# Transformer block with latent, self and cross attention plus expert layers

A Trainium2 kernel in raw Bass, and a series of changes to it. Each change is traced through the code, then its result is given.

`program` runs a chain of stages over token rows held in `core.x`; each stage opens an `nc.Block` with one instruction stream per engine, ordered only by counted semaphores. In `latent_stage` SP loads `w_raw` for each of eight head pairs, Pool splits it into high and low parts in one of two `w[k]` slots, and PE projects keys, values and queries into the single PSUM bank `proj`. Activation copies the keys to `k_raw` and the values to `vals`, DVE rotates the keys and splits keys and queries, and the sixteen score, exponential, clip and value steps of one pair overlap the projections of the next. `experts_stage` uses the same two-slot scheme: SP loads `gu_raw` and `down_raw`, Pool splits them into `gu[k]` and `down[k]`, PE multiplies, and DVE adds each expert's weighted rows to `h`. Waits grow with the pair or expert index, so one semaphore serves every iteration.

## The inputs

The reference program's inputs, by name, type and shape:

~~~text
x: float32 [2, 512, 256]
ctx_1024: float32 [2, 1024, 256]
g_xattn: float32 [2]
g_ffn: float32 [2]
L0_xattn_cos: float32 [1024, 32]
L0_xattn_sin: float32 [1024, 32]
L0_xattn_ln_lat_g: float32 [256]
L0_xattn_ln_lat_b: float32 [256]
L0_xattn_ln_ctx_g: float32 [256]
L0_xattn_ln_ctx_b: float32 [256]
L0_xattn_Wq: float32 [256, 1024]
L0_xattn_Wkv: float32 [256, 2048]
L0_xattn_Wo: float32 [1024, 256]
L0_xattn_bo: float32 [256]
L0_ffn_wq: float32 [256, 256]
L0_ffn_wk: float32 [256, 256]
L0_ffn_wv: float32 [256, 256]
L0_ffn_wo: float32 [256, 256]
L0_ffn_w_router: float32 [256, 8]
L0_ffn_wg: float32 [8, 256, 704]
L0_ffn_wu: float32 [8, 256, 704]
L0_ffn_wd: float32 [8, 704, 256]
L0_ffn_g1: float32 [256]
L0_ffn_g2: float32 [256]
L1_xattn_Wq: float32 [256, 256]
L1_xattn_bq: float32 [256]
L1_xattn_Wk: float32 [256, 256]
L1_xattn_bk: float32 [256]
L1_xattn_Wv: float32 [256, 256]
L1_xattn_bv: float32 [256]
L1_ffn_wg: float32 [256, 8]
L1_ffn_W: float32 [8, 256, 256]
L1_ffn_b: float32 [8, 256]
~~~

## The kernel

This version passes the check below. Parts that the changes do not touch are left out, as marked.

~~~python
import concourse.bass as bass
from concourse import mybir
from contextlib import ExitStack
FP32 = mybir.dt.float32
F32R = mybir.dt.float32r
BF16 = mybir.dt.bfloat16
U32 = mybir.dt.uint32
ALU = mybir.AluOpType
ACT = mybir.ActivationFunctionType
AX = mybir.AxisListType
P = 128
BATCH, SEQ, CTX, DIM = 2, 512, 1024, 256
TOK = BATCH * SEQ
CTOK = BATCH * CTX
NT, NCT = TOK // P, CTOK // P
KC = DIM // P
HALF = 512
LAT_HEADS, LAT_D = 16, 64
PAIRS = LAT_HEADS // 2
CLIP = 11.0
GROUPS, GH, HD = 4, 4, 16
HPAD = 32
EXPERTS, HIDDEN = 8, 704
CAPACITY = TOK // EXPERTS
FULL_CHUNKS = HIDDEN // P
REST = HIDDEN - FULL_CHUNKS * P
HCHUNKS = FULL_CHUNKS + 1
C_IDENT, C_SELDEN, C_TRI, C_SELPAIR, C_MASK, C_SUMS, C_IOTA = 0, 128, 256, 384, 512, 516, 580
C_CAUSQ, C_CAUSK, C_COS, C_SIN, C_END = 588, 716, 844, 908, 972
class Core:
    def __init__(self, nc, ctx):
        self.nc, self.sems = nc, []
        self.x = ctx.enter_context(nc.sbuf_tensor("x_rows", [P, NT, DIM], FP32))
        self.const = ctx.enter_context(nc.sbuf_tensor("const", [P, C_END], FP32))
        self.const_bf = ctx.enter_context(nc.sbuf_tensor("const_bf", [P, 4, P], BF16))
        self.par = ctx.enter_context(nc.sbuf_tensor("params", [P, 12], FP32))
        self.gates = ctx.enter_context(nc.sbuf_tensor("gates", [P, 4], FP32))
        self.eps = ctx.enter_context(nc.sbuf_tensor("eps", [P, 2], FP32))
# ... lines 39 to 41 left out
    def sem(self, name):
        self.sems.append(self.nc.alloc_semaphore(name=name))
        return self.sems[-1]
    def release(self):
        self.nc.clear_and_free_semaphores(self.sems)
        self.nc.all_engine_barrier()
        self.sems = []
# ... lines 49 to 52 left out
def load_stage(nc, core, x, const, par, gates):
    loaded, made, tanhed = core.sem("par_loaded"), core.sem("eps_made"), core.sem("gates_tanh")
    copied = core.sem("const_copied")
    with nc.Block() as block:
        @block.sync
        def _(sp):
            sp.dma_start(core.gates[:, :], gates.partition_broadcast(P)).then_inc(loaded, 16)
            sp.dma_start(core.const[:, :], const).then_inc(loaded, 16)
            sp.dma_start(core.par[:, :], par).then_inc(loaded, 16)
            sp.dma_start(core.x[:, :, :], x.rearrange("(t p) d -> p t d", p=P)).then_inc(loaded, 16)
            sp.wait_ge(loaded, 64)
        @block.gpsimd
        def _(pool):
            nc.gpsimd.memset(core.eps[:, 0:1], 1e-5).then_inc(made, 1)
            nc.gpsimd.memset(core.eps[:, 1:2], 1e-6).then_inc(made, 1)
            nc.gpsimd.memset(core.ones_bf, 1.0).then_inc(made, 1)
            pool.wait_ge(made, 3)
        @block.scalar
        def _(act):
            act.wait_ge(loaded, 64)
            nc.scalar.activation(core.gates[:, :], core.gates[:, :], ACT.Tanh).then_inc(tanhed, 1)
            act.wait_ge(tanhed, 1)
        @block.vector
        def _(dve):
            dve.wait_ge(loaded, 64)
            for dst, c in ((core.ident_bf, C_IDENT), (core.causq_bf, C_CAUSQ), (core.causk_bf, C_CAUSK)):
                nc.vector.tensor_copy(dst, core.const[:, c:c + P]).then_inc(copied, 1)
            dve.wait_ge(copied, 3)
def norm_stage(nc, core, tag, src, n, norms, gain, bias, hi, lo, keep=None, dram=None):
    with ExitStack() as ctx:
        def sb(name, shape, dt=FP32):
            return ctx.enter_context(nc.sbuf_tensor(f"{tag}_{name}", shape, dt))
# ... lines 85 to 90 left out
        banks = [ctx.enter_context(nc.psum_tensor(f"{tag}_bank{i}", [P, HALF], FP32)) for i in range(2)]
# ... lines 92 to 96 left out
        K = len(norms)
        with nc.Block() as block:
            if dram is not None:
                @block.sync
                def _(sp):
                    sp.dma_start(src[:, :, :], dram.rearrange("(t p) d -> p t d", p=P)).then_inc(loaded, 16)
            @block.vector
            def _(dve):
                if dram is not None:
                    dve.wait_ge(loaded, 16)
                for k, (kind, _eps) in enumerate(norms):
# ... lines 108 to 110 left out
                    for t in range(n):
                        nc.vector.bn_stats(stats[:, t, :], rows[:, t, :]).then_inc(stats_done, 1)
                    dve.wait_ge(stats_done, (k + 1) * n)
                    for t in range(n):
# ... lines 115 to 140 left out
            def _(pe):
                for j, (q, c) in enumerate(blocks):
                    pe.wait_ge(normed, (K - 1) * n + 4 * (q + 1))
                    if j >= 2:
                        pe.wait_ge(evacuated, j - 1)
                    for i in range(4):
                        last = nc.tensor.transpose(banks[j % 2][:, i * P:(i + 1) * P],
                                                   z[-1][:, 4 * q + i, c * P:(c + 1) * P], core.ident)
                    last.then_inc(turned, 1)
            @block.scalar
            def _(act):
                for k, (_kind, eps) in enumerate(norms):
                    act.wait_ge(var_ready, k + 1)
                    nc.scalar.activation(std[:, :], msq[:, :], ACT.Sqrt, bias=core.eps[:, eps:eps + 1]).then_inc(std_ready, 1)
                for j, (q, c) in enumerate(blocks):
                    act.wait_ge(turned, j + 1)
                    if j >= 2:
                        act.wait_ge(lo_done, j - 1)
                    scale = gain[:, c:c + 1] if gain is not None else 1.0
                    off = bias[:, c:c + 1] if bias is not None else 0.0
                    nc.scalar.activation(whole[:, j % 2, :], banks[j % 2][:, :], ACT.Identity, bias=off,
                                         scale=scale).then_inc(evacuated, 1)
def latent_stage(nc, core, lat, cn, w_dram, rope_dram, attn):
    W = 3 * P
    STEPS = BATCH * (CTX // P)
    KVB = NCT // 2
    E_LO, E_HI = float(2.718281828459045 ** -CLIP), float(2.718281828459045 ** CLIP)
    with ExitStack() as ctx:
        def sb(name, shape, dt=FP32):
            return ctx.enter_context(nc.sbuf_tensor(f"lat_{name}", shape, dt))
        def ps(name, shape):
            return ctx.enter_context(nc.psum_tensor(f"lat_{name}", shape, FP32))
        w_raw = sb("w_raw", [P, KC, W])
        w = [[sb(f"w{k}{s}", [P, KC, W], F32R) for s in ("hi", "lo")] for k in range(2)]
        kt = [[sb(f"kt{k}{s}", [P, CTOK], F32R) for s in ("hi", "lo")] for k in range(2)]
        qt = [[sb(f"qt{k}{s}", [P, TOK], F32R) for s in ("hi", "lo")] for k in range(2)]
        vals = [sb(f"v{k}", [P, NCT, P]) for k in range(2)]
        k_raw = sb("k_raw", [P, 2, 2, P])
        keys = sb("keys", [P, KVB, 2, P])
        rot_a, rot_b = sb("rot_a", [P, 2, P]), sb("rot_b", [P, 2, P])
        rope = sb("rope", [P, CTX // P, 3, 32])
        probs = sb("probs", [P, 4, 2, HALF])
        sums, inv = sb("sums", [32, HALF]), sb("inv", [P, HALF])
        scores = [ps(f"scores{i}", [P, 2, HALF]) for i in range(2)]
        outs, den, proj, turn = ps("outs", [P, HALF]), ps("den", [32, HALF]), ps("proj", [P, HALF]), ps("turn", [P, HALF])
        sum_cols = core.const[:, C_SUMS:C_SUMS + 64].rearrange("p (h m) -> p h m", h=2)
        sel_pair = core.const[0:32, C_SELPAIR:C_SELPAIR + P]
        names = ("w_loaded w_hi w_lo kv_full q_full rot_mul rope_made k_out keys_made v_made turned kt_hi kt_made qt_hi qt_made "
                 "scored exped clipped pv_done raw_done bc_full inv_q bc_done negsin").split()
        s = {n: core.sem(f"lat_{n}") for n in names}
        def pairs(eng, first, pair, end):
            first()
            pair(0, 0)
            with eng.Fori(0, (PAIRS - 2) // 2) as i:
# ... lines 195 to 198 left out
        with nc.Block() as block:
            @block.sync
            def _(sp):
                sp.dma_start(rope[:, :, 0, :], rope_dram[0]).then_inc(s["rope_made"], 16)
                sp.dma_start(rope[:, :, 2, :], rope_dram[1]).then_inc(s["rope_made"], 16)
                sp.dma_start(w_raw[:, :, :], w_dram[0]).then_inc(s["w_loaded"], 16)
                with sp.Fori(1, PAIRS) as p:
                    sp.wait_ge(s["w_lo"], p)
                    sp.dma_start(w_raw[:, :, :], w_dram[bass.ts(p, 1)].rearrange("a p k n -> p (a k) n")).then_inc(s["w_loaded"], 16)
            @block.gpsimd
            def _(pool):
                def split(p, k):
                    pool.wait_ge(s["w_loaded"], p * 16 + 16)
                    nc.gpsimd.tensor_copy(w[k][0][:, :, :], w_raw[:, :, :]).then_inc(s["w_hi"], 1)
                    pool.wait_ge(s["w_hi"], p + 1)
                    nc.gpsimd.tensor_tensor(w[k][1][:, :, :], w_raw[:, :, :], w[k][0][:, :, :].bitcast(FP32),
                                            ALU.subtract).then_inc(s["w_lo"], 1)
                for p in range(PAIRS):
                    if p >= 2:
                        pool.wait_ge(s["q_full"], (p - 1) * 2)
                    split(p, p % 2)
            @block.tensor
            def _(pe):
                def score(p, k, n):
                    if n == 0:
                        pe.wait_ge(s["kt_made"], p * 4 + 4)
                        pe.wait_ge(s["qt_made"], p * 2 + 2)
                    if not (isinstance(p, int) and 16 * p + n < 2):
                        pe.wait_ge(s["exped"], p * STEPS + (n - 1))
# ... lines 228 to 234 left out
                def values(p, k, n):
                    b, c = divmod(n, STEPS // 2)
                    if n == 0:
                        pe.wait_ge(s["v_made"], p * KVB + KVB)
                    if c == 0:
                        pe.wait_ge(s["raw_done"], p * 4 + 2 * b)
# ... lines 241 to 248 left out
                    last.then_inc(s["pv_done"], 1)
                def project_kv(p, k, j):
                    if j == 0:
                        pe.wait_ge(s["w_lo"], p + 1)
                        pe.wait_ge(s["qt_made"], p * 2)
                    else:
                        pe.wait_ge(s["v_made"], p * KVB + j)
                    for i in range(2):
                        rows = slice((2 * j + i) * P, (2 * j + i + 1) * P)
                        for c in range(KC):
                            last = products(nc, proj[:, i * 256:(i + 1) * 256], [x[:, c, rows] for x in cn],
                                            [x[:, c, P:3 * P] for x in w[k]], c == 0, c == KC - 1)
                    last.then_inc(s["kv_full"], 1)
                def project_q(p, k, b):
                    if b == 0:
                        pe.wait_ge(s["v_made"], p * KVB + KVB)
                    else:
                        pe.wait_ge(s["qt_made"], p * 2 + 1)
                    for c in range(KC):
                        last = products(nc, proj[:, :], [x[:, c, 0:P] for x in w[k]],
                                        [x[:, c, b * SEQ:(b + 1) * SEQ] for x in lat], c == 0, c == KC - 1)
                    last.then_inc(s["q_full"], 1)
                def turn_keys(p, i):
                    if i:
                        pe.wait_ge(s["kt_made"], p * 4 + i)
                    elif not isinstance(p, int) or p >= 1:
                        pe.wait_ge(s["bc_done"], p * 2 - 2)
                    pe.wait_ge(s["keys_made"], p * KVB + (2 * i + 2))
                    for j in range(4):
                        last = nc.tensor.transpose(turn[:, j * P:(j + 1) * P], keys[:, 2 * i + j // 2, j % 2, :], core.ident)
                    last.then_inc(s["turned"], 1)
                def spread_sums(p, b):
                    if b:
                        pe.wait_ge(s["bc_done"], p * 2 + 1)
                    elif not isinstance(p, int) or p < PAIRS - 1:
                        pe.wait_ge(s["kt_made"], p * 4 + 8)
                    else:
                        pe.wait_ge(s["bc_done"], p * 2)
                    pe.wait_ge(s["raw_done"], p * 4 + (2 * b + 2))
                    nc.tensor.matmul(turn[:, :], sel_pair, sums[:, :], start=True, stop=True).then_inc(s["bc_full"], 1)
                def first():
                    for j in range(KVB):
# ... lines 291 to 296 left out
                def pair(p, k):
                    ahead = not (isinstance(p, int) and p == PAIRS - 1)
                    for n in range(STEPS):
                        if n + 1 < STEPS:
                            score(p, k, n + 1)
                        elif ahead:
                            score(p + 1, 1 - k, 0)
                        if ahead and n < KVB:
                            project_kv(p + 1, 1 - k, n)
                        if n == 1 and not (isinstance(p, int) and p == 0):
                            spread_sums(p - 1, 1)
                        if ahead and 6 <= n < 10:
                            turn_keys(p + 1, n - 6)
                        if ahead and n in (8, 9):
                            project_q(p + 1, 1 - k, n - 8)
                        if n == 10:
                            spread_sums(p, 0)
                        values(p, k, n)
# ... lines 315 to 318 left out
            def _(act):
                def exp(p, n):
                    act.wait_ge(s["scored"], p * STEPS + (n + 1))
                    if not (isinstance(p, int) and 16 * p + n < 4):
                        act.wait_ge(s["pv_done"], p * STEPS + (n - 3))
                    nc.scalar.activation(probs[:, n % 4, :, :], scores[n % 2][:, :, :], ACT.Exp,
                                         scale=LAT_D ** -0.5).then_inc(s["exped"], 1)
                def values_out(p, k, j):
                    act.wait_ge(s["kv_full"], p * KVB + (j + 1))
                    if not (isinstance(p, int) and p * KVB + j < 2):
                        act.wait_ge(s["keys_made"], p * KVB + (j - 1))
                    both = proj[:, :].rearrange("p (t n) -> p t n", t=2)
                    nc.scalar.copy(k_raw[:, j % 2, :, :], both[:, :, 0:P]).then_inc(s["k_out"], 1)
                    nc.scalar.copy(vals[k][:, 2 * j:2 * j + 2, :], both[:, :, P:2 * P]).then_inc(s["v_made"], 1)
                def raw_out(p, b):
                    act.wait_ge(s["pv_done"], p * STEPS + 8 * (b + 1))
                    nc.scalar.copy(attn[:, bass.ts(p, 1), b * SEQ:(b + 1) * SEQ], outs[:, :].unsqueeze(1)).then_inc(s["raw_done"], 1)
                    nc.scalar.copy(sums[:, :], den[:, :]).then_inc(s["raw_done"], 1)
                def first():
                    for j in range(KVB):
                        values_out(0, 0, j)
                def pair(p, k):
                    ahead = not (isinstance(p, int) and p == PAIRS - 1)
                    for n in range(STEPS):
                        exp(p, n)
                        if n == 0 and not (isinstance(p, int) and p == 0):
                            raw_out(p - 1, 1)
                        if ahead and n < KVB:
                            values_out(p + 1, 1 - k, n)
                        if n == 8:
                            raw_out(p, 0)
                def end():
                    raw_out(PAIRS - 1, 1)
                pairs(act, first, pair, end)
            @block.vector
            def _(dve):
                def clip(p, n):
                    dve.wait_ge(s["exped"], p * STEPS + (n + 1))
                    nc.vector.tensor_scalar(probs[:, n % 4, :, :], probs[:, n % 4, :, :], E_HI, E_LO,
                                            ALU.min, ALU.max).then_inc(s["clipped"], 1)
                def rotate(p, j):
                    t = (2 * j) % (CTX // P)
                    dve.wait_ge(s["k_out"], p * KVB + (j + 1))
                    ps_k = k_raw[:, j % 2, :, :]
                    if not (isinstance(p, int) and p * KVB + j == 0):
                        dve.wait_ge(s["keys_made"], p * KVB + j)
                    nc.vector.tensor_tensor(rot_a[:, :, :].rearrange("p t (g d) -> p t g d", d=32),
                                            ps_k.rearrange("p t (g d) -> p t g d", d=32),
                                            rope[:, t:t + 2, 0, :].unsqueeze(2).to_broadcast([P, 2, 4, 32]),
                                            ALU.mult).then_inc(s["rot_mul"], 1)
                    for half in range(2):
                        dst = rot_b[:, :, :].rearrange("p t (g a d) -> p t g a d", a=2, d=32)[:, :, :, half, :]
                        src = ps_k.rearrange("p t (g a d) -> p t g a d", a=2, d=32)[:, :, :, 1 - half, :]
                        nc.vector.tensor_tensor(dst, src, rope[:, t:t + 2, 1 + half, :].unsqueeze(2).to_broadcast([P, 2, 2, 32]),
                                                ALU.mult).then_inc(s["rot_mul"], 1)
                    dve.wait_ge(s["rot_mul"], p * (3 * KVB) + 3 * (j + 1))
                    nc.vector.tensor_tensor(keys[:, j, :, :], rot_a[:, :, :], rot_b[:, :, :], ALU.add).then_inc(s["keys_made"], 1)
                def split_keys(p, k, i):
                    cols = slice(i * HALF, (i + 1) * HALF)
                    dve.wait_ge(s["turned"], p * 4 + (i + 1))
                    nc.vector.tensor_copy(kt[k][0][:, cols], turn[:, :]).then_inc(s["kt_hi"], 1)
                    dve.wait_ge(s["kt_hi"], p * 4 + (i + 1))
                    nc.vector.tensor_tensor(kt[k][1][:, cols], turn[:, :], kt[k][0][:, cols].bitcast(FP32),
                                            ALU.subtract).then_inc(s["kt_made"], 1)
                def split_queries(p, k, b):
                    cols = slice(b * SEQ, (b + 1) * SEQ)
                    dve.wait_ge(s["q_full"], p * 2 + (b + 1))
                    nc.vector.tensor_copy(qt[k][0][:, cols], proj[:, :]).then_inc(s["qt_hi"], 1)
                    dve.wait_ge(s["qt_hi"], p * 2 + (b + 1))
                    nc.vector.tensor_tensor(qt[k][1][:, cols], proj[:, :], qt[k][0][:, cols].bitcast(FP32),
                                            ALU.subtract).then_inc(s["qt_made"], 1)
                def normalise(p, b, q):
                    cols = slice(q * P, (q + 1) * P)
# ... lines 392 to 398 left out
                def first():
                    dve.wait_ge(s["rope_made"], 32)
                    nc.vector.tensor_scalar(rope[:, :, 1, :], rope[:, :, 2, :], -1.0, None, ALU.mult).then_inc(s["negsin"], 1)
                    dve.wait_ge(s["negsin"], 1)
# ... lines 403 to 408 left out
                def pair(p, k):
                    ahead = not (isinstance(p, int) and p == PAIRS - 1)
                    for n in range(STEPS):
                        clip(p, n)
                        if ahead and n < KVB:
                            rotate(p + 1, n)
                        if 1 <= n < 5 and not (isinstance(p, int) and p == 0):
                            normalise(p - 1, 1, n - 1)
                        if ahead and 6 <= n < 10:
                            split_keys(p + 1, 1 - k, n - 6)
                        if ahead and n in (8, 9):
                            split_queries(p + 1, 1 - k, n - 8)
                        if 11 <= n < 15:
                            normalise(p, 0, n - 11)
# ... lines 423 to 426 left out
def add_projected(nc, core, tag, attn, w_dram, n_chunks, base, out, bias_dram=None, gate=None):
    with ExitStack() as ctx:
        w = ctx.enter_context(nc.sbuf_tensor(f"{tag}_w", [P, n_chunks, DIM], FP32))
        bias = ctx.enter_context(nc.sbuf_tensor(f"{tag}_bias", [P, DIM], FP32))
        tmp = ctx.enter_context(nc.sbuf_tensor(f"{tag}_tmp", [P, NT, DIM], FP32))
        banks = [ctx.enter_context(nc.psum_tensor(f"{tag}_bank{i}", [P, DIM], FP32)) for i in range(2)]
        w_loaded, full, biased, added = (core.sem(f"{tag}_{n}") for n in ("w_loaded", "full", "biased", "added"))
        with nc.Block() as block:
            @block.sync
            def _(sp):
                sp.dma_start(w[:, :, :], w_dram).then_inc(w_loaded, 16)
                if bias_dram is not None:
                    sp.dma_start(bias[:, :], bias_dram.partition_broadcast(P)).then_inc(w_loaded, 16)
            @block.tensor
            def _(pe):
                pe.wait_ge(w_loaded, 32 if bias_dram is not None else 16)
                for t in range(NT):
                    if t >= 2:
                        pe.wait_ge(biased if bias_dram is not None else added, t - 1)
                    for c in range(n_chunks):
                        last = nc.tensor.matmul(banks[t % 2][:, :], attn[:, c, t * P:(t + 1) * P], w[:, c, :],
                                                start=c == 0, stop=c == n_chunks - 1)
                    last.then_inc(full, 1)
            @block.vector
            def _(dve):
                if bias_dram is not None:
                    dve.wait_ge(w_loaded, 32)
                for t in range(NT):
                    dve.wait_ge(full, t + 1)
                    if bias_dram is None:
                        nc.vector.tensor_tensor(out[:, t, :], banks[t % 2][:, :], base[:, t, :], ALU.add).then_inc(added, 1)
                    else:
                        nc.vector.tensor_tensor(tmp[:, t, :], banks[t % 2][:, :], bias[:, :], ALU.add).then_inc(biased, 1)
                        dve.wait_ge(biased, t + 1)
                        nc.vector.scalar_tensor_tensor(out[:, t, :], tmp[:, t, :], gate, base[:, t, :],
                                                       ALU.mult, ALU.add).then_inc(added, 1)
                dve.wait_ge(added, NT)
def small_attention(nc, core, tag, qsrc, ksrc, wq, wkv, causal, attn, rope_tab=None, bias_dram=None):
# ... lines 465 to 467 left out
    KB = nkt // 4
    QB = NT // 4
    NPROJ = QB + KB
    UNITS = NT * GH
    STEPS = BATCH * per_b * 2
    SCALE = HD ** -0.5
    with ExitStack() as ctx:
        def sb(name, shape, dt=FP32):
            return ctx.enter_context(nc.sbuf_tensor(f"{tag}_{name}", shape, dt))
        def ps(name, shape):
            return ctx.enter_context(nc.psum_tensor(f"{tag}_{name}", shape, FP32))
# ... lines 479 to 497 left out
            def _(sp):
                if bias_dram is not None:
                    sp.dma_start(bias[:, :, :], bias_dram.partition_broadcast(P)).then_inc(s["bias_loaded"], 16)
            @block.gpsimd
            def _(pool):
                for buf in (qp, kp, vp):
                    nc.gpsimd.memset(buf[:, :, :, HD:HPAD], 0.0).then_inc(s["preset"], 1)
                pool.wait_ge(s["preset"], 3)
                for buf in (kp, vp):
                    nc.gpsimd.memset(buf[:, :, :, HD:HD + 1], 1.0).then_inc(s["preset"], 1)
# ... lines 508 to 710 left out
def add_heads(nc, core, attn, gate):
    with ExitStack() as ctx:
        banks = [ctx.enter_context(nc.psum_tensor(f"heads_bank{i}", [P, P], FP32)) for i in range(2)]
        turned, added = core.sem("heads_turned"), core.sem("heads_added")
        with nc.Block() as block:
            @block.tensor
            def _(pe):
                for u in range(NT * GROUPS):
                    t, g = divmod(u, GROUPS)
                    if u >= 2:
                        pe.wait_ge(added, u - 1)
                    nc.tensor.transpose(banks[u % 2][:, :], attn[:, g, t * P:(t + 1) * P], core.ident).then_inc(turned, 1)
            @block.vector
            def _(dve):
                for u in range(NT * GROUPS):
                    t, g = divmod(u, GROUPS)
                    dve.wait_ge(turned, u + 1)
                    part = core.x[:, t, g * 64:(g + 1) * 64].rearrange("p (h d) -> p h d", d=HD)
                    nc.vector.scalar_tensor_tensor(part, banks[u % 2][:, :].rearrange("p (h d) -> p h d", d=HPAD)[:, :, 0:HD],
                                                   gate, part, ALU.mult, ALU.add).then_inc(added, 1)
                dve.wait_ge(added, NT * GROUPS)
class Chain:
    def __init__(self, eng, sem):
        self.eng, self.sem, self.n = eng, sem, 0
    def then(self, instruction):
        instruction.then_inc(self.sem, 1)
        self.n += 1
        self.eng.wait_ge(self.sem, self.n)
def router_probs(nc, core, dve, chain, logits_full, e_ready, exp_done, bank, buf, small):
    def wide(v):
# ... lines 741 to 749 left out
def route_stage(nc, core, tokens, w_dram, combine):
    with ExitStack() as ctx:
        def sb(name, shape, dt=FP32):
            return ctx.enter_context(nc.sbuf_tensor(f"route_{name}", shape, dt))
# ... lines 754 to 757 left out
        bank = ctx.enter_context(nc.psum_tensor("route_bank", [P, HALF], FP32))
# ... lines 759 to 761 left out
        with nc.Block() as block:
            @block.sync
            def _(sp):
                sp.dma_start(w[0][:, :, :], w_dram).then_inc(w_loaded, 16)
            @block.tensor
            def _(pe):
                pe.wait_ge(w_split, 2)
                for t in range(NT):
                    for c in range(KC):
                        last = products(nc, bank[:, t * EXPERTS:(t + 1) * EXPERTS], [x[:, c, t * P:(t + 1) * P] for x in tokens],
                                        [x[:, c, :] for x in w[1:]], c == 0, c == KC - 1)
                last.then_inc(full, 1)
            @block.scalar
            def _(act):
                act.wait_ge(e_ready, 1)
                nc.scalar.activation(probs[:, :, :], probs[:, :, :], ACT.Exp).then_inc(exp_done, 1)
            @block.vector
            def _(dve):
                chain = Chain(dve, steps)
                dve.wait_ge(w_loaded, 16)
                nc.vector.tensor_copy(w[1][:, :, :], w[0][:, :, :]).then_inc(w_split, 1)
                dve.wait_ge(w_split, 1)
# ... lines 784 to 799 left out
def experts_stage(nc, core, tokens, combine, h, gu_dram, down_dram):
    GU = 2 * HIDDEN
    with ExitStack() as ctx:
        def sb(name, shape, dt=FP32):
            return ctx.enter_context(nc.sbuf_tensor(f"moe_{name}", shape, dt))
# ... lines 805 to 810 left out
        gbank = [ctx.enter_context(nc.psum_tensor(f"moe_g{i}", [P, HALF], FP32)) for i in range(2)]
        ubank = [ctx.enter_context(nc.psum_tensor(f"moe_u{i}", [P, HALF], FP32)) for i in range(2)]
        ybank = [ctx.enter_context(nc.psum_tensor(f"moe_y{i}", [P, DIM], FP32)) for i in range(2)]
        names = "loaded hi lo units silus wholes hid_hi hid_lo y_full y_added".split()
        s = {n: core.sem(f"moe_{n}") for n in names}
        HC = BATCH * HCHUNKS
        def rows_of(c):
            return slice(0, P) if c < FULL_CHUNKS else slice(P - REST, P)
        with nc.Block() as block:
            @block.sync
            def _(sp):
                with sp.Fori(0, EXPERTS) as e:
                    sp.wait_ge(s["lo"], e * 2)
                    sp.dma_start(gu_raw[:, :, :], gu_dram[bass.ts(e, 1)].rearrange("a p k n -> p (a k) n")).then_inc(s["loaded"], 16)
                    sp.dma_start(down_raw[:, :, :], down_dram[bass.ts(e, 1)].rearrange("a p k n -> p (a k) n")).then_inc(s["loaded"], 16)
            @block.gpsimd
            def _(pool):
                def split(e, k, prev):
                    pool.wait_ge(s["loaded"], e * 32 + 32)
                    if prev:
                        pool.wait_ge(s["y_full"], e * NT - NT)
                    nc.gpsimd.tensor_copy(gu[k][0][:, :, :], gu_raw[:, :, :]).then_inc(s["hi"], 1)
                    nc.gpsimd.tensor_copy(down[k][0][:, :, :], down_raw[:, :, :]).then_inc(s["hi"], 1)
                    pool.wait_ge(s["hi"], e * 2 + 2)
                    nc.gpsimd.tensor_tensor(gu[k][1][:, :, :], gu_raw[:, :, :], gu[k][0][:, :, :].bitcast(FP32),
                                            ALU.subtract).then_inc(s["lo"], 1)
                    nc.gpsimd.tensor_tensor(down[k][1][:, :, :], down_raw[:, :, :], down[k][0][:, :, :].bitcast(FP32),
                                            ALU.subtract).then_inc(s["lo"], 1)
                for e in range(EXPERTS):
                    split(e, e % 2, e >= 2)
            @block.tensor
            def _(pe):
                with pe.Fori(0, EXPERTS // 2) as i:
                    for k in range(2):
                        e = i * 2 + k
                        pe.wait_ge(s["lo"], e * 2 + 2)
# ... lines 847 to 873 left out
            def _(act):
                with act.Fori(0, EXPERTS) as e:
                    for u in range(HC):
                        c = u % HCHUNKS
                        act.wait_ge(s["units"], e * HC + (u + 1))
                        if u >= 2:
                            act.wait_ge(s["wholes"], e * HC + (u - 1))
                        else:
                            act.wait_ge(s["wholes"], e * HC)
                        src = gbank[u % 2][:, :] if c < FULL_CHUNKS else gbank[u % 2][0:REST, :]
                        nc.scalar.activation(silu[rows_of(c), u % 2, :], src, ACT.Silu).then_inc(s["silus"], 1)
                        act.wait_ge(s["wholes"], e * HC + (u + 1))
                        if c == 0 and u:
                            act.wait_ge(s["y_full"], e * NT + 4)
                        elif c == 0:
                            act.wait_ge(s["y_full"], e * NT)
                        nc.scalar.copy(hid[0][rows_of(c), c, :], whole[rows_of(c), u % 2, :]).then_inc(s["hid_hi"], 1)
            @block.vector
            def _(dve):
                with dve.Fori(0, EXPERTS) as e:
                    for n in range(BATCH):
                        for c in range(HCHUNKS):
                            u = n * HCHUNKS + c
                            rows = rows_of(c)
                            dve.wait_ge(s["silus"], e * HC + (u + 1))
                            if u >= 2:
                                dve.wait_ge(s["hid_lo"], e * HC + (u - 1))
                            else:
                                dve.wait_ge(s["hid_lo"], e * HC)
                            up = (ubank if c < FULL_CHUNKS else gbank)[u % 2][rows, :]
                            nc.vector.tensor_tensor(whole[rows, u % 2, :], up, silu[rows, u % 2, :], ALU.mult).then_inc(s["wholes"], 1)
                            dve.wait_ge(s["hid_hi"], e * HC + (u + 1))
                            nc.vector.tensor_tensor(hid[1][rows, c, :], whole[rows, u % 2, :], hid[0][rows, c, :].bitcast(FP32),
                                                    ALU.subtract).then_inc(s["hid_lo"], 1)
                        for t in range(4):
                            y = n * 4 + t
                            dve.wait_ge(s["y_full"], e * NT + (y + 1))
                            nc.vector.scalar_tensor_tensor(h[:, y, :], ybank[y % 2][:, :], combine[:, y, bass.ts(e, 1)], h[:, y, :],
                                                           ALU.mult, ALU.add).then_inc(s["y_added"], 1)
                dve.wait_ge(s["y_added"], EXPERTS * NT)
# ... lines 914 to 917 left out
        def _(dve):
            nc.vector.scalar_tensor_tensor(core.x[:, :, :].rearrange("p t d -> p (t d)"), h[:, :, :].rearrange("p t d -> p (t d)"),
                                           gate, core.x[:, :, :].rearrange("p t d -> p (t d)"), ALU.mult, ALU.add).then_inc(added, 1)
            dve.wait_ge(added, 1)
def switch_stage(nc, core, tokens, wr_dram, w_dram, bias_dram, gate, out):
    with ExitStack() as ctx:
        def sb(name, shape, dt=FP32):
            return ctx.enter_context(nc.sbuf_tensor(f"switch_{name}", shape, dt))
# ... lines 926 to 934 left out
        bank = ctx.enter_context(nc.psum_tensor("switch_bank", [P, HALF], FP32))
        locs = ctx.enter_context(nc.psum_tensor("switch_locs", [P, HALF], FP32))
        turn = ctx.enter_context(nc.psum_tensor("switch_turn", [EXPERTS, 2, HALF], FP32))
        acc = [ctx.enter_context(nc.psum_tensor(f"switch_acc{i}", [P, HALF], FP32)) for i in range(4)]
# ... lines 939 to 941 left out
        UNITS = 1 + EXPERTS // 2
        with nc.Block() as block:
            @block.sync
            def _(sp):
                sp.dma_start(wr[0][:, :, :], wr_dram).then_inc(s["loaded"], 16)
                sp.dma_start(w[0][:, :, :, :], w_dram).then_inc(s["loaded"], 16)
                sp.dma_start(bias[:, :], bias_dram).then_inc(s["loaded"], 16)
                for t in range(NT):
                    sp.wait_ge(s["y_done"], (t + 1) * (UNITS + 1))
                    sp.dma_start(out[t * P:(t + 1) * P, :], core.x[:, t, :]).then_inc(s["stored"], 16)
                sp.wait_ge(s["stored"], NT * 16)
            @block.gpsimd
            def _(pool):
                pool.wait_ge(s["loaded"], 48)
                nc.gpsimd.tensor_copy(w[1][:, :, :, :], w[0][:, :, :, :]).then_inc(s["w_hi"], 1)
                pool.wait_ge(s["w_hi"], 1)
                nc.gpsimd.tensor_tensor(w[2][:, :, :, :], w[0][:, :, :, :], w[1][:, :, :, :].bitcast(FP32),
                                        ALU.subtract).then_inc(s["w_lo"], 1)
            @block.tensor
            def _(pe):
# ... lines 962 to 974 left out
                for t in range(NT):
                    last = nc.tensor.transpose(turn[:, t // 4, (t % 4) * P:(t % 4 + 1) * P], kept[:, t, :], core.ident)
                last.then_inc(s["turned"], 1)
                pe.wait_ge(s["turned_out"], 1)
                pe.wait_ge(s["w_lo"], 1)
                for u in range(NT * UNITS):
                    t, i = divmod(u, UNITS)
# ... lines 982 to 991 left out
            def _(act):
                act.wait_ge(s["e_ready"], 1)
                nc.scalar.activation(probs[:, :, :], probs[:, :, :], ACT.Exp).then_inc(s["exp_done"], 1)
                act.wait_ge(s["turned"], 1)
                nc.scalar.copy(weights_t[:, :], turn[:, :, :].rearrange("p a n -> p (a n)")).then_inc(s["turned_out"], 1)
            @block.vector
            def _(dve):
# ... lines 999 to 1038 left out
def split_stage(nc, core, tag, jobs):
    with ExitStack() as ctx:
        raw = [ctx.enter_context(nc.sbuf_tensor(f"{tag}_raw{i}", list(hi.shape), FP32)) for i, (_d, hi, _l) in enumerate(jobs)]
        loaded = [core.sem(f"{tag}_loaded{i}") for i in range(len(jobs))]
        hi_done, lo_done = core.sem(f"{tag}_hi"), core.sem(f"{tag}_lo")
        with nc.Block() as block:
            @block.sync
            def _(sp):
                for i, (dram, _hi, _lo) in enumerate(jobs):
                    sp.dma_start(raw[i][:, :, :], dram).then_inc(loaded[i], 16)
            @block.scalar
            def _(act):
                for i, (_dram, hi, _lo) in enumerate(jobs):
                    act.wait_ge(loaded[i], 16)
                    nc.scalar.copy(hi[:, :, :], raw[i][:, :, :]).then_inc(hi_done, 1)
            @block.vector
            def _(dve):
                for i, (_dram, hi, lo) in enumerate(jobs):
                    dve.wait_ge(hi_done, i + 1)
                    nc.vector.tensor_tensor(lo[:, :, :], raw[i][:, :, :], hi[:, :, :].bitcast(FP32), ALU.subtract).then_inc(lo_done, 1)
                dve.wait_ge(lo_done, len(jobs))
def program(nc, a, out):
    with ExitStack() as ctx:
        core = Core(nc, ctx)
        par, gates = core.par, core.gates
        load_stage(nc, core, a["x"], a["const"], a["par"], a["gates"])
        def pair(stack, name, cols):
            return [stack.enter_context(nc.sbuf_tensor(f"{name}_{x}", [P, KC, cols], F32R)) for x in ("hi", "lo")]
        with ExitStack() as st:
            attn = st.enter_context(nc.sbuf_tensor("lat_attn", [P, PAIRS, TOK], FP32))
            with ExitStack() as src:
                lat, cn = pair(src, "lat", TOK), pair(src, "cn", CTOK)
                norm_stage(nc, core, "nc", None, NCT, [("ln", 0)], par[:, 4:6], par[:, 6:8], *cn, dram=a["ctx"])
                norm_stage(nc, core, "nl", core.x, NT, [("ln", 0), ("ln", 0)], par[:, 0:2], par[:, 2:4], *lat)
                latent_stage(nc, core, lat, cn, a["lat_w"], a["lat_rope"], attn)
            add_projected(nc, core, "lo", attn, a["lat_wo"], PAIRS, core.x, core.x, a["lat_bo"], gates[:, 0:1])
        core.release()
        with ExitStack() as st:
            h = st.enter_context(nc.sbuf_tensor("ffn_h", [P, NT, DIM], FP32))
            attn = st.enter_context(nc.sbuf_tensor("self_attn", [P, GROUPS, TOK], FP32))
            with ExitStack() as src:
                r = pair(src, "r1", TOK)
                norm_stage(nc, core, "n1", core.x, NT, [("ln", 0), ("rms", 1)], par[:, 8:10], None, *r, keep=h)
                wq, wkv = pair(src, "sq", GROUPS * 64), pair(src, "skv", GROUPS * 128)
                split_stage(nc, core, "s1", [(a["self_wq"], *wq), (a["self_wkv"], *wkv)])
                rope = [core.const[:, c:c + 64].rearrange("p (t d) -> p t d", d=HD) for c in (C_COS, C_SIN)]
                small_attention(nc, core, "self", r, r, wq, wkv, True, attn, rope_tab=rope)
            add_projected(nc, core, "so", attn, a["self_wo"], GROUPS, h, h)
            core.release()
            with ExitStack() as src:
                r = pair(src, "r2", TOK)
                combine = src.enter_context(nc.sbuf_tensor("combine", [P, NT, EXPERTS], FP32))
                norm_stage(nc, core, "n2", h, NT, [("rms", 1)], par[:, 10:12], None, *r)
                route_stage(nc, core, r, a["route_w"], combine)
                experts_stage(nc, core, r, combine, h, a["moe_gu"], a["moe_down"])
            gated_add(nc, core, "moe_add", h, gates[:, 2:3])
        core.release()
        with ExitStack() as st:
            attn = st.enter_context(nc.sbuf_tensor("ctx_attn", [P, GROUPS, TOK], FP32))
            r, c = pair(st, "r3", TOK), pair(st, "ctx", CTOK)
            wq, wkv = pair(st, "cq", GROUPS * 64), pair(st, "ckv", GROUPS * 128)
            norm_stage(nc, core, "n3", core.x, NT, [("ln", 0)], None, None, *r)
            split_stage(nc, core, "s3", [(a["ctx_wq"], *wq), (a["ctx_wkv"], *wkv), (a["ctx_t"], *c)])
            small_attention(nc, core, "cross", r, c, wq, wkv, False, attn, bias_dram=a["ctx_bias"])
            add_heads(nc, core, attn, gates[:, 1:2])
        core.release()
        with ExitStack() as st:
            r = pair(st, "r4", TOK)
            norm_stage(nc, core, "n4", core.x, NT, [("ln", 0)], None, None, *r)
            switch_stage(nc, core, r, a["sw_router"], a["sw_w"], a["sw_b"], gates[:, 3:4], out)
def constants():
    import numpy as np
    c = np.zeros((P, C_END), np.float32)
    r = np.arange(P)
    c[:, C_IDENT:C_IDENT + P] = np.eye(P)
    c[:, C_SELDEN:C_SELDEN + P] = r[:, None] == HPAD * (r[None, :] // HPAD) + HD
    c[:, C_TRI:C_TRI + P] = r[:, None] < r[None, :]
# ... lines 1116 to 1165 left out
def kernel(**inputs):
# ... lines 1167 to 1172 left out
    for name, a in layouts(inputs).items():
        arrays[f"in_{name}"] = a
        args[name] = nc.dram_tensor(f"in_{name}", a.shape, _mybir.dt.from_np(a.dtype), kind="ExternalInput").ap()
    out = nc.dram_tensor("out_0", (TOK, DIM), _mybir.dt.float32, kind="ExternalOutput").ap()
# ... lines 1177 to 1180 left out
~~~

## The check

Each version is built for the chip and then run in the instruction-level simulator with its race detector on. The run must end, and the outputs must be finite and agree with the reference within bounds. A version can fail by a data race (a PSUM bank conflict among them), a semaphore race, a deadlock, NaN or inf, wrong values, a read of memory that it has not written, or a refusal by the build. The simulator fills memory that was never written with NaN and refuses most reads of bytes that still belong to an earlier tile.

## Change 1, to the kernel above

~~~diff
--- before.py
+++ after.py
@@ -836,8 +836,11 @@
                                             ALU.subtract).then_inc(s["lo"], 1)
                     nc.gpsimd.tensor_tensor(down[k][1][:, :, :], down_raw[:, :, :], down[k][0][:, :, :].bitcast(FP32),
                                             ALU.subtract).then_inc(s["lo"], 1)
-                for e in range(EXPERTS):
-                    split(e, e % 2, e >= 2)
+                split(0, 0, False)
+                split(1, 1, False)
+                with pool.Fori(1, EXPERTS // 2) as i:
+                    split(i * 2, 0, True)
+                    split(i * 2 + 1, 1, True)
             @block.tensor
             def _(pe):
                 with pe.Fori(0, EXPERTS // 2) as i:
@@ -1057,7 +1060,7 @@
                     dve.wait_ge(hi_done, i + 1)
                     nc.vector.tensor_tensor(lo[:, :, :], raw[i][:, :, :], hi[:, :, :].bitcast(FP32), ALU.subtract).then_inc(lo_done, 1)
                 dve.wait_ge(lo_done, len(jobs))
-def program(nc, a, out):
+def program(nc, a, out, until=99):
     with ExitStack() as ctx:
         core = Core(nc, ctx)
         par, gates = core.par, core.gates
@@ -1073,6 +1076,8 @@
                 latent_stage(nc, core, lat, cn, a["lat_w"], a["lat_rope"], attn)
             add_projected(nc, core, "lo", attn, a["lat_wo"], PAIRS, core.x, core.x, a["lat_bo"], gates[:, 0:1])
         core.release()
+        if until < 2:
+            return store(nc, core, out)
         with ExitStack() as st:
             h = st.enter_context(nc.sbuf_tensor("ffn_h", [P, NT, DIM], FP32))
             attn = st.enter_context(nc.sbuf_tensor("self_attn", [P, GROUPS, TOK], FP32))
@@ -1085,6 +1090,8 @@
                 small_attention(nc, core, "self", r, r, wq, wkv, True, attn, rope_tab=rope)
             add_projected(nc, core, "so", attn, a["self_wo"], GROUPS, h, h)
             core.release()
+            if until < 3:
+                return store(nc, core, out, h)
             with ExitStack() as src:
                 r = pair(src, "r2", TOK)
                 combine = src.enter_context(nc.sbuf_tensor("combine", [P, NT, EXPERTS], FP32))
@@ -1093,6 +1100,8 @@
                 experts_stage(nc, core, r, combine, h, a["moe_gu"], a["moe_down"])
             gated_add(nc, core, "moe_add", h, gates[:, 2:3])
         core.release()
+        if until < 4:
+            return store(nc, core, out)
         with ExitStack() as st:
             attn = st.enter_context(nc.sbuf_tensor("ctx_attn", [P, GROUPS, TOK], FP32))
             r, c = pair(st, "r3", TOK), pair(st, "ctx", CTOK)
@@ -1102,10 +1111,20 @@
             small_attention(nc, core, "cross", r, c, wq, wkv, False, attn, bias_dram=a["ctx_bias"])
             add_heads(nc, core, attn, gates[:, 1:2])
         core.release()
+        if until < 5:
+            return store(nc, core, out)
         with ExitStack() as st:
             r = pair(st, "r4", TOK)
             norm_stage(nc, core, "n4", core.x, NT, [("ln", 0)], None, None, *r)
             switch_stage(nc, core, r, a["sw_router"], a["sw_w"], a["sw_b"], gates[:, 3:4], out)
+def store(nc, core, out, rows=None):
+    rows = core.x if rows is None else rows
+    stored = core.sem("stored")
+    with nc.Block() as block:
+        @block.sync
+        def _(sp):
+            sp.dma_start(out.rearrange("(t p) d -> p t d", p=P), rows[:, :, :]).then_inc(stored, 16)
+            sp.wait_ge(stored, 16)
 def constants():
     import numpy as np
     c = np.zeros((P, C_END), np.float32)
~~~

The change rolls the Pool engine's loop over `split` in `experts_stage` into two peeled calls and a `Fori`, and adds an `until` argument and a `store` helper to `program`. Two things are to be checked: whether the rolled `split` calls wait on the same `loaded`, `hi` and `y_full` counts for every expert, and whether the default `until` leaves the emitted stages as they were.

`pool.Fori(1, EXPERTS // 2)` runs i = 1, 2, 3, so its two calls take e = 2 to 7 in slots 0 and 1, which is e % 2, with `prev` true; the peeled calls supply e = 0 and 1 with `prev` false. SP adds 32 to `loaded` per expert and the wait is `e * 32 + 32`, from 32 to 256. The two copies of each `split` bring `hi` to `e * 2 + 2` ahead of its wait. The `y_full` wait, `e * NT - NT`, runs from 8 to 48: eight row blocks for every expert through e - 2, the previous user of the slot. The slot index is a Python constant and the register enters only wait values, so every expert has its proper counts.

`program` took three parameters, `nc, a, out`, and the diff edits no caller, so `until` is 99. The tests `until < 2` to `until < 5` are Python comparisons at build time and all are false. No `return store(...)` is taken, `store` allocates no semaphore, and the stages follow in the same order through `switch_stage`.

Verdict: it passes the check.

Result: the version passed the check.

## Change 2, on top of change 1

~~~diff
--- before.py
+++ after.py
@@ -213,10 +213,12 @@
                     pool.wait_ge(s["w_hi"], p + 1)
                     nc.gpsimd.tensor_tensor(w[k][1][:, :, :], w_raw[:, :, :], w[k][0][:, :, :].bitcast(FP32),
                                             ALU.subtract).then_inc(s["w_lo"], 1)
-                for p in range(PAIRS):
-                    if p >= 2:
-                        pool.wait_ge(s["q_full"], (p - 1) * 2)
-                    split(p, p % 2)
+                split(0, 0)
+                split(1, 1)
+                with pool.Fori(0, (PAIRS - 2) // 2) as i:
+                    for k in range(2):
+                        pool.wait_ge(s["q_full"], i * 4 + 2 * k + 2)
+                        split(i * 2 + (2 + k), k)
             @block.tensor
             def _(pe):
                 def score(p, k, n):
@@ -836,11 +838,8 @@
                                             ALU.subtract).then_inc(s["lo"], 1)
                     nc.gpsimd.tensor_tensor(down[k][1][:, :, :], down_raw[:, :, :], down[k][0][:, :, :].bitcast(FP32),
                                             ALU.subtract).then_inc(s["lo"], 1)
-                split(0, 0, False)
-                split(1, 1, False)
-                with pool.Fori(1, EXPERTS // 2) as i:
-                    split(i * 2, 0, True)
-                    split(i * 2 + 1, 1, True)
+                for e in range(EXPERTS):
+                    split(e, e % 2, e >= 2)
             @block.tensor
             def _(pe):
                 with pe.Fori(0, EXPERTS // 2) as i:
~~~

The change rolls the weight split in `latent_stage` into two peeled calls and a `pool.Fori`, and returns the split in `experts_stage` to a Python loop. Two things are to be checked: whether each `q_full` wait in the loop covers the last read of the `w[k]` about to be overwritten, and whether the unrolled `split` calls keep the `loaded`, `hi` and `y_full` counts for every expert.

`pool.Fori(0, (PAIRS - 2) // 2)` runs i = 0, 1, 2, and with k = 0, 1 the pair is p = 2i + 2 + k, from 2 to 7, in slot p % 2. The wait `i * 4 + 2 * k + 2` takes the values 2, 4, 6, 8, 10, 12, which is 2(p - 1). `project_q` raises `q_full` twice per pair, so the count includes both projections of pair p - 2, the slot's previous user. Its `project_kv` reads came earlier: `project_q` first waits for `v_made` at `p * KVB + KVB`, and every `v_made` copy waits for its `kv_full`. The Trainium skill's page "TensorE: Matmul & The Clock Gate" says matmuls complete in program order, so the increment on `last` covers its whole group. The slot is free.

In `experts_stage`, `range(EXPERTS)` gives e = 0 to 7, slot e % 2, `prev` from e = 2. Two loads per expert add 32 to `loaded`, against `e * 32 + 32`; two copies bring `hi` to `e * 2 + 2`; `y_full` at `e * NT - NT`, 8 to 48, is the total through expert e - 2. All three counts fit.

Verdict: it passes the check.

Result: the version passed the check.

## Change 3, on top of change 2

~~~diff
--- before.py
+++ after.py
@@ -175,7 +175,6 @@
         kt = [[sb(f"kt{k}{s}", [P, CTOK], F32R) for s in ("hi", "lo")] for k in range(2)]
         qt = [[sb(f"qt{k}{s}", [P, TOK], F32R) for s in ("hi", "lo")] for k in range(2)]
         vals = [sb(f"v{k}", [P, NCT, P]) for k in range(2)]
-        k_raw = sb("k_raw", [P, 2, 2, P])
         keys = sb("keys", [P, KVB, 2, P])
         rot_a, rot_b = sb("rot_a", [P, 2, P]), sb("rot_b", [P, 2, P])
         rope = sb("rope", [P, CTX // P, 3, 32])
@@ -185,7 +184,7 @@
         outs, den, proj, turn = ps("outs", [P, HALF]), ps("den", [32, HALF]), ps("proj", [P, HALF]), ps("turn", [P, HALF])
         sum_cols = core.const[:, C_SUMS:C_SUMS + 64].rearrange("p (h m) -> p h m", h=2)
         sel_pair = core.const[0:32, C_SELPAIR:C_SELPAIR + P]
-        names = ("w_loaded w_hi w_lo kv_full q_full rot_mul rope_made k_out keys_made v_made turned kt_hi kt_made qt_hi qt_made "
+        names = ("w_loaded w_hi w_lo kv_full q_full rot_mul rope_made keys_made v_made turned kt_hi kt_made qt_hi qt_made "
                  "scored exped clipped pv_done raw_done bc_full inv_q bc_done negsin").split()
         s = {n: core.sem(f"lat_{n}") for n in names}
         def pairs(eng, first, pair, end):
@@ -254,6 +253,7 @@
                         pe.wait_ge(s["w_lo"], p + 1)
                         pe.wait_ge(s["qt_made"], p * 2)
                     else:
+                        pe.wait_ge(s["keys_made"], p * KVB + j)
                         pe.wait_ge(s["v_made"], p * KVB + j)
                     for i in range(2):
                         rows = slice((2 * j + i) * P, (2 * j + i + 1) * P)
@@ -263,6 +263,7 @@
                     last.then_inc(s["kv_full"], 1)
                 def project_q(p, k, b):
                     if b == 0:
+                        pe.wait_ge(s["keys_made"], p * KVB + KVB)
                         pe.wait_ge(s["v_made"], p * KVB + KVB)
                     else:
                         pe.wait_ge(s["qt_made"], p * 2 + 1)
@@ -327,11 +328,8 @@
                                          scale=LAT_D ** -0.5).then_inc(s["exped"], 1)
                 def values_out(p, k, j):
                     act.wait_ge(s["kv_full"], p * KVB + (j + 1))
-                    if not (isinstance(p, int) and p * KVB + j < 2):
-                        act.wait_ge(s["keys_made"], p * KVB + (j - 1))
-                    both = proj[:, :].rearrange("p (t n) -> p t n", t=2)
-                    nc.scalar.copy(k_raw[:, j % 2, :, :], both[:, :, 0:P]).then_inc(s["k_out"], 1)
-                    nc.scalar.copy(vals[k][:, 2 * j:2 * j + 2, :], both[:, :, P:2 * P]).then_inc(s["v_made"], 1)
+                    nc.scalar.copy(vals[k][:, 2 * j:2 * j + 2, :],
+                                   proj[:, :].rearrange("p (t n) -> p t n", t=2)[:, :, P:2 * P]).then_inc(s["v_made"], 1)
                 def raw_out(p, b):
                     act.wait_ge(s["pv_done"], p * STEPS + 8 * (b + 1))
                     nc.scalar.copy(attn[:, bass.ts(p, 1), b * SEQ:(b + 1) * SEQ], outs[:, :].unsqueeze(1)).then_inc(s["raw_done"], 1)
@@ -360,8 +358,8 @@
                                             ALU.min, ALU.max).then_inc(s["clipped"], 1)
                 def rotate(p, j):
                     t = (2 * j) % (CTX // P)
-                    dve.wait_ge(s["k_out"], p * KVB + (j + 1))
-                    ps_k = k_raw[:, j % 2, :, :]
+                    dve.wait_ge(s["kv_full"], p * KVB + (j + 1))
+                    ps_k = proj[:, :].rearrange("p (t n) -> p t n", t=2)[:, :, 0:P]
                     if not (isinstance(p, int) and p * KVB + j == 0):
                         dve.wait_ge(s["keys_made"], p * KVB + j)
                     nc.vector.tensor_tensor(rot_a[:, :, :].rearrange("p t (g d) -> p t g d", d=32),
@@ -838,8 +836,11 @@
                                             ALU.subtract).then_inc(s["lo"], 1)
                     nc.gpsimd.tensor_tensor(down[k][1][:, :, :], down_raw[:, :, :], down[k][0][:, :, :].bitcast(FP32),
                                             ALU.subtract).then_inc(s["lo"], 1)
-                for e in range(EXPERTS):
-                    split(e, e % 2, e >= 2)
+                split(0, 0, False)
+                split(1, 1, False)
+                with pool.Fori(1, EXPERTS // 2) as i:
+                    split(i * 2, 0, True)
+                    split(i * 2 + 1, 1, True)
             @block.tensor
             def _(pe):
                 with pe.Fori(0, EXPERTS // 2) as i:
~~~

The change removes `k_raw` and `k_out`, makes `rotate` read keys straight from `proj`, adds `keys_made` waits before projections, and rolls the experts' `split` loop. Two things are to be checked: whether `rotate` and `values_out`, both released by `kv_full`, can read the `proj` bank without conflict, and whether the `keys_made` and `v_made` waits hold `project_kv` and `project_q` until both have finished, without deadlock.

`proj` is [P, HALF] in fp32, 2048 bytes per partition: one PSUM bank. `rotate` on DVE now waits for `kv_full` at `p * KVB + (j + 1)` and reads columns 0-127 and 256-383 in three multiplies. `values_out` on Activation waits for the same count and copies columns 128-255 and 384-511. For block 0 of pair 0 both waits are `kv_full` >= 1, released by one matmul. `values_out` waits on neither `rot_mul` nor `keys_made`, and `rotate` does not wait on `v_made`, so the copy into `vals[0]` and the multiplies into `rot_a` and `rot_b` are unordered. The Trainium skill's page "PSUM — Partial Sum Buffer" makes two engines in one bank and quadrant at once a collision, read against read and disjoint columns included, with wrong data on the chip.

`project_kv` for j > 0 waits for both semaphores at `p * KVB + j`, and `project_q` with b = 0 at `p * KVB + KVB`. `keys_made` follows the `rot_mul` wait, so all three reads are over; `rotate` needs an earlier projection and no later PE work, so there is no deadlock. These waits order PE after the two readers and leave the readers unordered with each other: a data race on `proj`.

Verdict: it fails with a data race.

Result: the version failed with a data race.

~~~text
PsumBankConflict: PSUM bank conflict (core 0): Activation READ(lat_proj) and the earlier DVE READ(lat_proj) both use PSUM bank 6, partitions 0-31, and nothing orders them: the earlier instruction is DVE instruction #133 and engine Activation is only synchronized with DVE instructions through #129. Two engines may not access one 2048-byte PSUM bank within the same 32-partition quadrant at the same time, reads included and whether or not their bytes overlap (here partitions 0-127 on DVE and 0-127 on Activation): the bank is one single-ported RAM per partition and the hardware does not arbitrate. On trn2 the NEFF runs to completion and NRT reports TRAINIUM_NC_ERROR_TYPE_PSUM_COLLISION (NRT_EXEC_COMPLETED_WITH_ERR, code 1004), a colliding read can return corrupted data and a colliding Activation or DVE write is mostly dropped; measured for every pairing of a PE write, an Activation read or write and a DVE read or write in one block, clean across quadrants and across banks. Order the two with a semaphore wait, or put them on different banks. (neuron-cc's scheduler fences such pairs, in a pass concourse does not run; Tile serializes the accesses to each PSUM bank.)
[cut]
~~~
